# A change to a kernel

A Trainium2 kernel in raw Bass. Each change is traced through the code before it is run; then its result is given, and at the end why.

## The inputs

From the reference program:

~~~python
kernel_name = 'mk_adj_preln_d4_adj_r2_0abb9e'
~~~

The reference program's inputs, by name, type and shape:

~~~text
x: float32 [2048, 128]
adj: float32 [2048, 2048]
L0_gnn_W: float32 [128, 128]
L0_gnn_b: float32 [128]
L1_gnn_W1: float32 [64, 128]
L1_gnn_W2: float32 [64, 64]
L1_gnn_W3: float32 [64, 128]
L1_gnn_U1: float32 [2, 128, 128]
L1_gnn_U2: float32 [2, 128, 128]
L1_gnn_ln_g: float32 [128]
L1_gnn_ln_b: float32 [128]
L2_gnn_W: float32 [128, 128]
L3_gnn_weight: float32 [128, 128]
L3_gnn_bias: float32 [128]
~~~

## The kernel

This version passes the check below. Parts that the changes do not touch are left out, as marked.

~~~python
from contextlib import ExitStack, contextmanager
import numpy as np
import concourse.bass as bass
from concourse import mybir
ALU = mybir.AluOpType
ACT = mybir.ActivationFunctionType
AX = mybir.AxisListType
F32 = mybir.dt.float32
I32 = mybir.dt.int32
U8 = mybir.dt.uint8
P = 128
N = 2048
NT = N // P
DA = 64
BK = 512
G = BK // P
NB = NT // G
STEPS = 2
TOP_P = 0.9
LN_EPS = 1e-5
# ... lines 21 to 27 left out
AHEAD = 7.0
ROUNDING = 2e-5
LEAN = 0.2
# ... lines 31 to 37 stand in the diff
TIE = 8
UNSURE = 4
WINDOW = 32
SETS = 8
# ... lines 42 to 45 left out
W1T, W3T, W2T, U1T, U2T, L2WT, L3WT = 0, 1, 2, 3, 5, 7, 8
B0, LNG, LNB, B3 = 0, 1, 2, 3
class Steps:
    def __init__(self, eng, sem):
        self.eng, self.sem, self.base, self.n = eng, sem, 0, 0
    def put(self, ins):
        ins.then_inc(self.sem, 1)
        self.n += 1
    def wait(self, back=0):
        self.eng.wait_ge(self.sem, self.base + self.n - back)
    def __call__(self, ins):
        self.put(ins)
        self.wait()
    def settle(self):
        self.eng.sem_inc(self.sem, 1)
        self.n += 1
    @contextmanager
    def loop(self, i, trips, each):
        at = self.base + self.n
        self.base, self.n = at + i * each, 0
        yield
        assert self.n == each, (self.n, each)
        self.base, self.n = at + trips * each, 0
def over(ap, shape):
    return ap.unsqueeze(2).to_broadcast(shape)
def gnn_kernel(nc, x, adj, W0, b0, W1, W2, W3, U1, U2, ln_g, ln_b, L2W, L3W, b3, out):
    x_rows = x.rearrange("(t p) c -> p t c", p=P)
# ... lines 73 to 79 stand in the diff
    with ExitStack() as ctx:
        def sb(name, shape, dt=F32):
            return ctx.enter_context(nc.sbuf_tensor(name, shape, dt))
        def sem(name):
            return ctx.enter_context(nc.semaphore(name))
        AT = sb("AT", [P, UNITS, NT, UNIT])
        row = AT[:, :, :, :].rearrange("p u j c -> p (u j c)").rearrange("p (r n) -> p r n", n=N)
        EA = sb("EA", [P, G, N])
        EB = row[:, 0:G, :]
        K = sb("K", [P, NT, P])
        hr = sb("hr", [P, NT, P])
        R = sb("R", [P, NT, P])
        XT = sb("XT", [P, N])
        XR = XT[:, :].rearrange("p (t c) -> p t c", c=P)
        keys = K[0:DA, :, :].rearrange("p t c -> p (t c)")
        wide_keys = K[:, :, :].rearrange("p t c -> p (t c)")
        ST = [sb(f"ST{i}", [P, BK]) for i in range(2)]
        T = sb("T", [P, G, P])
        WT = sb("WT", [P, 9, P])
# ... lines 99 to 108 stand in the diff
                for m in range(2)]
        lists = row[:, 9, 3 * BK:4 * BK]
        L, LS = [lists[:, m * G * WINDOW:(m + 1) * G * WINDOW].rearrange("p (k e) -> p k e", k=G) for m in range(2)]
        CUT, MK = [row[:, 9, m * BK + BK // 2:m * BK + BK // 2 + G * (WINDOW - 1)].rearrange("p (k e) -> p k e", k=G)
                   for m in (1, 2)]
        V, CU = [lists[:, BK // 2 + m * G * TOP:BK // 2 + (m + 1) * G * TOP].rearrange("p (k e) -> p k e", k=G)
                 for m in range(2)]
        junks = [row[:, 10, k * BK:(k + 1) * BK].bitcast(U8) for k in range(G)]
        xa_rows = row[:, 6, :].rearrange("p (t c) -> p t c", c=P)
        xaT = row[:, 7, :]
# ... lines 119 to 125 stand in the diff
        rs = sb("rs", [P, NT])
        nd = sb("nd", [P, NT])
        cs = sb("cs", [P, NT])
        es = sb("es", [P, NT])
        esc = sb("esc", [P, NT])
        Dn = sb("Dn", [P, NT])
        ri = sb("ri", [P, NT])
        ndr = sb("ndr", [P, NT])
        ex = sb("ex", [P, 2, 3 * NT])
        sm = sb("sm", [P, 6, G])
        negmax = sb("negmax", [P, 2, G])
        mxv = sb("mxv", [P, 2])
        Z = sb("Z", [P, 2, G])
# ... lines 139 to 143 left out
        soft, num, den, pa, pb, ahead, seen8, after, f_old = [se[:, m, :] for m in range(9)]
# ... lines 145 to 171 left out
        PS = ctx.enter_context(nc.psum_tensor("PS", [P, 8, BK], F32))
        def bank(b):
            return PS[:, b, :]
# ... lines 175 to 178 left out
        names = """in_x in_small ident_ok expo_ok wt_t wt_ok nat_sum nat_act at_t at_out pw_in pw_out h_ready h_t h_st
            s_mm s_out nd_ok deg_t deg_s deg_d1 deg_d2 y_ok ps_mm ps_st ps_t ps_u ps_row ps_z z_dma
            sums x1_ok late_in dve_steps act_steps pool_steps k_mm k_out t1_mm t1_out q_mm q_out
            logits_ok negmax_ok exp_ok round_steps kept_ok e_turned e_copied ex_mm ex_ok
# ... lines 183 to 189 stand in the diff
         k_mm, k_out, t1_mm, t1_out, q_mm, q_out, logits_ok, negmax_ok, exp_ok, round_steps,
         kept_ok, e_turned, e_copied, ex_mm, ex_ok, ex_turned, exT_ok, z_mm, z_ok,
# ... lines 192 to 198 stand in the diff
        x1_dma = [sem(f"x1_dma{i}") for i in range(NB)]
        at_back = [sem(f"at_back{i}") for i in range(NB)]
        out_done = [sem(f"out_done{i}") for i in range(2)]
        one_from = {"pe": (s_mm, h_t, ps_t, xc_mm, mx_mm, h3_t),
                    "act": (h_st, s_out, ps_st, mx_sb), "dve": (ps_row,)}
        def start_at_one(eng, name):
            for s in one_from[name]:
# ... lines 206 to 219 stand in the diff
            by_act = sum(summed_by_act(s) for s in range(t + 1))
            return (nat_act, by_act) if summed_by_act(t) else (nat_sum, t + 1 - by_act)
        def half(gi, k):
            return 4 * (k % 2) if gi in BOTH else 0
        def sums_by(gi, m=0):
            return 2 * ((2 * G - 1) * (gi - gi // NB - 1) + G * m)
        block = ctx.enter_context(nc.Block())
        raw = hr
        small = [(W0s, W0), (BC[:, B0, :], b0.unsqueeze(0).to_broadcast([P, P])), (raw[0:DA, 0, :], W1),
# ... lines 229 to 233 left out
        def _(sp):
            for s in range(G):
                sp.dma_start(EA[:, s, :], adj_tiles[:, s, :]).then_inc(nat_in[s], 16)
                if s == 0:
                    sp.dma_start(K[:, :, :], x_rows).then_inc(in_x, 16)
            for t in range(G, NT):
                done, count = row_sum_done(t - G)
                sp.wait_ge(at_t, 4 * (t - G + 1))
                sp.wait_ge(done, count)
                sp.dma_start(EA[:, t % G, :], adj_tiles[:, t, :]).then_inc(nat_in[t % G], 16)
            sp.wait_ge(deg_s, 1)
            sp.dma_start(deg_dram, ST[1][0:NT, 0:P]).then_inc(deg_d1, 16)
            sp.wait_ge(deg_d1, 16)
            sp.wait_ge(at_t, 4 * NT)
            sp.dma_start(EA[:, 3, :], deg_dram.rearrange("t p -> (t p)").unsqueeze(0).to_broadcast([P, N]))\
              .then_inc(deg_d2, 16)
            sp.wait_ge(at_out, 4 * NT + 4)
            with sp.Fori(0, UNITS) as u:
                sp.dma_start(keep_at[:, bass.ds(u, 1), :, :], AT[:, bass.ds(u, 1), :, :]).then_inc(at_saved, 16)
            for b in range(NB):
                sp.wait_ge(x1_ok, b + 1)
                sp.dma_start(keep_x1[:, b * G:(b + 1) * G, :], K[:, b * G:(b + 1) * G, :]).then_inc(x1_dma[b], 16)
# ... lines 256 to 275 stand in the diff
                sp.dma_start(natural(t), adj_tiles[:, t, :]).then_inc(natural_in(t)[0], 16)
            sp.wait_ge(exp_ok, 2 * NT)
# ... lines 278 to 307 stand in the diff
            for b in range(NB):
                sp.wait_ge(out_ok, b + 1)
# ... lines 310 to 313 left out
        def _(pool):
            pool.memset(ident[:, :], 0.0).then_inc(pool_steps, 1)
# ... lines 316 to 318 left out
            pool.memset(ex[:, 0, :], -0.5).then_inc(expo_ok, 1)
            pool.memset(ex[:, 1, :], 0.5).then_inc(expo_ok, 1)
            pool.wait_ge(ident_ok, 1)
            pool.wait_ge(expo_ok, 2)
            def power(dst, src, e, n, count):
                pool.wait_ge(pw_in, count)
                pool.tensor_tensor(dst, src, ex[:, e, 0:n], ALU.pow).then_inc(pw_out, 1)
# ... lines 326 to 338 left out
            pool.wait_ge(pw_out, n + NB - 1)
# ... lines 340 to 342 left out
            pool.wait_ge(zero_ok, NB - 1)
            pool.memset(ST[1][DA:P, :], 0.0).then_inc(zero_ok, 1)
            pool.wait_ge(zero_ok, NB)
            power(sm[:, 3, :], sm[:, 2, :], 0, G, n + NB)
            n += NB
            pool.wait_ge(pw_out, n)
            keys_zeroed(NB - 1, NB)
            pool.wait_ge(zero_ok, NB + 1)
            power(esc[:, :], cs[:, :], 1, NT, n + 1)
            n += 1
            for gi in range(STEPS * NB):
                pool.wait_ge(exp_ok, G * gi + G)
# ... lines 355 to 370 stand in the diff
            pool.wait_ge(bias_ok, 1)
            pool.tensor_tensor(hy[:, 5, :], hy[:, 2, :], ex[:, 1, 0:NT], ALU.pow).then_inc(roots_ok, 1)
            for c0, c1, done in ((G, NT, NT - G), (0, G, NT)):
                pool.wait_ge(h3_sq, done)
                pool.wait_ge(mx_sq, done)
                pool.tensor_tensor(hy[:, 3:5, c0:c1], hy[:, 0:2, c0:c1],
                                   ex[:, 1, 0:2 * (c1 - c0)].rearrange("p (a b) -> p a b", a=2), ALU.pow)\
                    .then_inc(roots_ok, 1)
            power(hy[:, 3, :], hy[:, 0, :], 1, NT, n + 1)
            n += 1
            for b in range(NB):
                pool.wait_ge(fin_sq, G * (b + 1))
# ... lines 383 to 385 left out
        def _(pe):
            def turn(dst, src):
                p = src.shape[0]
                return pe.transpose(dst, src, ident[0:p, 0:p])
            start_at_one(pe, "pe")
            pe.wait_ge(ident_ok, 1)
            with pe.Fori(0, NB) as i:
                for s in range(G):
# ... lines 394 to 407 left out
                    if s == 3:
# ... lines 409 to 414 left out
                        mm.then_inc(s_mm, 1)
# ... lines 416 to 422 left out
            turn(bank(6)[:, 0:P], raw[:, 8, :]).then_inc(wt_t, 1)
            pe.wait_ge(nd_ok, 1)
            turn(bank(2)[0:NT, 0:P], nd[:, :]).then_inc(deg_t, 1)
            def first_rows(b):
# ... lines 427 to 429 left out
                    pe.wait_ge(ps_row, 1 + b)
                for k in range(4):
# ... lines 432 to 438 stand in the diff
                    pe.wait_ge(un_st, u)
                    pe.wait_ge(un_row, min(u, UNITS))
                left = hr if p == 0 else Xf
                for j in range(NT):
                    if j % HALF == 0:
                        pe.wait_ge(slab_in[j // HALF], 16 * (u + 1))
                    mm = pe.matmul(bank(6)[:, 2 * P:4 * P], left[:, j, :], slab[:, j, :],
                                   start=(j == 0), stop=(j == NT - 1))
                    if j == HALF - 1:
                        mm.then_inc(un_half, 1)
                    if j == 0:
                        for k in range(2):
                            pe.matmul(bank(6)[:, (2 + k) * P:(3 + k) * P], left[:, 2 * c + k, :], ident[:, :],
# ... lines 452 to 458 stand in the diff
                    for k in range(2):
                        tr = turn(bank(6)[:, (2 + k) * P:(3 + k) * P], st[:, k * P:(k + 1) * P])
                    tr.then_inc(un_t, 1)
                if u > 0:
                    pe.wait_ge(un_z, u)
                for k in range(2):
                    mm = pe.matmul(bank(7)[:, (2 + k) * P:(3 + k) * P], st[:, k * P:(k + 1) * P], WT[:, U1T + p, :],
                                   start=True, stop=True)
                mm.then_inc(un_pr, 1)
# ... lines 468 to 540 left out
            def logits(step, g, k):
# ... lines 542 to 555 left out
                mm.then_inc(logits_ok, 1)
            def unit(step, g, u, early=False):
                pe.wait_ge(mean_ok, NB * step + (2 if early else min(g + 3, NB)))
                if step + g > 0:
                    pe.wait_ge(z_ok, G * (NB * step + g))
                unit_sums(u)
                unit_rows(u)
            def result_turned(step, g, k):
# ... lines 564 to 566 left out
                if c > 0:
                    pe.wait_ge(z_ok, c)
                pe.wait_ge(q_out, min(gi + 3, NB + 1 if step == 0 else 2 * NB))
                src = xa_rows[:, G * g + k, :] if step == 0 else T[:, k, :]
                turn(bank(7)[:, 0:P], src).then_inc(ex_turned, 1)
# ... lines 572 to 580 stand in the diff
                left = hr if step == 0 else xa_rows
                if k == 0:
                    pe.wait_ge(kept_ok, gi + 1)
                    pe.wait_ge(mean_ok, min(gi + 3, NB * (step + 1)))
                    pe.wait_ge(un_st, units_by(gi + 1))
                    pe.wait_ge(un_z, units_by(gi + 1))
                c = G * gi + k
                def turns(b):
                    u = 4 * c + b
                    if u > 1:
                        pe.wait_ge(e_copied, u - 1)
                    elif u == 0:
                        pe.wait_ge(ps_st, 1 + NB)
                    for n in range(4):
                        j = 4 * b + n
                        tr = turn(bank(4 + b % 2)[:, n * P:(n + 1) * P], cands[k][:, j * P:(j + 1) * P])
                    tr.then_inc(e_turned, 1)
                def mults(b):
                    u = 4 * c + b
                    pe.wait_ge(e_copied, u + 1)
                    if b == 0 and c > 0:
                        pe.wait_ge(ex_ok, c)
                    for n in range(4):
                        j = 4 * b + n
                        mm = pe.matmul(bank(6)[:, 0:P], stg[b % 2][:, n * P:(n + 1) * P], left[:, j, :],
                                       start=(j == 0), stop=(j == NT - 1))
                    mm.then_inc(ex_mm, 1)
                turns(0)
                turns(1)
                if k > 0:
                    result_turned(step, g, k - 1)
                if between:
                    between()
                mults(0)
                if k > 0:
                    projected(step, g, k - 1)
                turns(2)
                mults(1)
                turns(3)
                mults(2)
                mults(3)
# ... lines 622 to 627 stand in the diff
                          start=True, stop=True).then_inc(k_mm, 1)
            for step in range(STEPS):
                if step == 0:
                    pe.wait_ge(q_out, 1)
                    pe.wait_ge(zero_ok, NB)
# ... lines 633 to 640 left out
                    pe.wait_ge(zero_ok, NB + 1)
# ... lines 642 to 662 left out
                for g in range(NB):
                    more = g < NB - 1
                    if step == 0 and not more:
                        pe.wait_ge(exp_ok, NT)
# ... lines 667 to 669 left out
                    if g > 0 and more:
                        logits(step, g + 1, 1)
# ... lines 672 to 677 stand in the diff
                            if k < UNITS_IN[NB * step]:
                                unit(step, 0, units_by(NB * step) + k, True)
# ... lines 680 to 686 left out
                if step == 0:
                    later_keys(2)
                    pe.wait_ge(q_out, NB + 1)
                    for n in range(3):
                        pe.wait_ge(k_out, NB + n + 1)
# ... lines 692 to 720 stand in the diff
                for k in range(4):
                    mm = pe.matmul(bank(4 + n)[:, k * P:(k + 1) * P], ST[n % 2][:, k * P:(k + 1) * P],
                                   WT[:, L2WT, :], start=True, stop=True)
                mm.then_inc(m_t, 1)
            def own_part(b):
                for k in range(4):
                    mm = pe.matmul(bank(b)[:, k * P:(k + 1) * P], XT[:, (b * G + k) * P:(b * G + k + 1) * P],
                                   WT[:, L2WT, :], start=True, stop=True)
                mm.then_inc(hw_mm, 1)
            def combined(i, part):
                q = i % 2
                if part == 0:
                    pe.wait_ge(ps_st, 1 + NB + i + 1)
                    pe.wait_ge(ps_row, 1 + NB + i)
                    for k in range(4):
                        tr = turn(bank(6)[:, k * P:(k + 1) * P], ST[q][:, k * P:(k + 1) * P])
                    tr.then_inc(ps_t, 1)
                elif part == 1:
                    pe.wait_ge(h3_ok, i + 1)
                    pe.wait_ge(x2_ok, NB)
                    for k in range(4):
                        tr = turn(bank(1)[:, k * P:(k + 1) * P], h3_rows[q][:, k, :])
                    tr.then_inc(h3_t, 1)
                else:
                    pe.wait_ge(h3_st, 1 + i)
                    pe.wait_ge(mx_sb, 1 + i)
                    for k in range(4):
                        mm = pe.matmul(bank(2)[:, k * P:(k + 1) * P], hs[:, k * P:(k + 1) * P], WT[:, L3WT, :],
                                       start=True, stop=True)
                    mm.then_inc(mx_mm, 1)
            PARTS = {1: 0, 11: 1, 14: 2}
# ... lines 752 to 758 stand in the diff
                    mm = pe.matmul(halves(4 + i % 2), R[:, j, :], AT[:, 2 * b:2 * b + 2, j, :],
                                   start=(j == 0), stop=(j == NT - 1))
# ... lines 761 to 764 left out
                mm.then_inc(ps_mm, 1)
            for part in range(3):
                combined(NB - 1, part)
            def last_rows(b):
                q = b % 2
                pe.wait_ge(ps_st, 1 + 2 * NB + b + 1)
                if b > 1:
                    pe.wait_ge(ps_row, 1 + 2 * NB + b - 1)
                    pe.wait_ge(fin_sq, G * (b - 1))
# ... lines 774 to 788 left out
        def _(act):
            def settle():
                act.sem_inc(act_steps, 1)
            def copy(dst, src):
                return act.activation(dst, src, ACT.Copy)
# ... lines 794 to 862 left out
            copy(ST[1][0:DA, :], bank(7)[0:DA, :]).then_inc(q_out, 1)
# ... lines 864 to 869 left out
            def queries(step, g):
                gi = NB * step + g
                act.wait_ge(t1_mm, gi + 1)
                copy(ST[0][0:DA, :], bank(7)[0:DA, :]).then_inc(t1_out, 1)
                act.wait_ge(q_mm, gi + 1)
                copy(ST[1][0:DA, :], bank(7)[0:DA, :]).then_inc(q_out, 1)
            def unit_sums(u):
                act.wait_ge(un_half, 2 * u + 2)
                if u > 1:
# ... lines 879 to 885 stand in the diff
                        j = 2 * c + k
                        o = act.activation(Xf[:, j, :], bank(6)[:, (2 + k) * P:(3 + k) * P], ACT.Copy,
# ... lines 888 to 898 stand in the diff
                unit_sums(u)
                unit_rows(u)
            def exponential(step, g, k):
                gi = NB * step + g
                E = EA if g % 2 == 0 else EB
                if k == 0 and gi > 1:
                    act.wait_ge(root_ok, gi - 1)
                    act.wait_ge(kept_ok, gi - 1)
                if k == 0 and gi == 1:
                    act.wait_ge(at_saved, 16 * UNITS)
                act.wait_ge(negmax_ok, G * gi + k + 1)
                b = half(gi, k)
                act.activation(E[:, k, :], PS[:, b:b + 4, :].rearrange("p a b -> p (a b)"), ACT.Exp,
                               bias=negmax[:, g % 2, k:k + 1],
                               accum_out=Z[:, g % 2, k:k + 1]).then_inc(exp_ok, 1)
# ... lines 914 to 925 left out
            def sums_below(step, g, m, tiles):
# ... lines 927 to 930 left out
                act.wait_ge(th_ok, 2 * (gi - gi // NB - 1) + m + 1)
                n += 2 * tiles[0]
                for k in tiles:
                    for f, func in enumerate((ACT.Relu, ACT.Sign)):
                        if n > 1:
                            act.wait_ge(sum_ok, n - 1)
                        act.activation(act_junk[f], E[:, k, :], func, scale=-1.0, bias=th[:, k:k + 1],
                                       accum_out=below[:, f, k:k + 1]).then_inc(sum_ok, 1)
                        n += 1
            def attend(step, g, k, between=None):
                gi = NB * step + g
                def result_out(k):
                    c = G * gi + k
                    act.wait_ge(ex_turned, c + 1)
# ... lines 945 to 951 stand in the diff
                    act.wait_ge(e_turned, u + 1)
                    if u > 1:
                        act.wait_ge(ex_mm, u - 1)
                    copy(stg[b % 2], bank(4 + b % 2)).then_inc(e_copied, 1)
                    if b == 1 and k > 0:
                        result_out(k - 1)
# ... lines 958 to 969 stand in the diff
                for k in range(G):
                    exponential(step, 0, k)
# ... lines 972 to 974 left out
                for g in range(NB):
                    last = sum(UNITS_IN[:NB * step + g + 1])
                    more = g < NB - 1
# ... lines 978 to 982 left out
                    if more:
                        exponential(step, g + 1, 0)
                    elif step == 0:
# ... lines 986 to 994 stand in the diff
                            exponential(step, g + 1, k + 1)
                        if g == 0:
# ... lines 997 to 1001 left out
                    if more:
# ... lines 1003 to 1006 left out
                        sums_below(step, g + 1, 1, (2,))
                    while u < last:
# ... lines 1009 to 1014 stand in the diff
                act.wait_ge(h2_t, b + 1)
                copy(XT[:, b * BK:(b + 1) * BK], bank(4 + b)).then_inc(h2_st, 1)
            for n in range(NB):
                act.wait_ge(m_mm, NT)
                if n > 1:
                    act.wait_ge(m_t, n - 1)
                copy(ST[n % 2][:, :], bank(n)).then_inc(m_st, 1)
            act.wait_ge(m_t, NB)
            for i in range(NB + 1):
                if i > 0:
# ... lines 1025 to 1028 left out
                    copy(hs, bank(1)).then_inc(h3_st, 1)
# ... lines 1030 to 1068 left out
        def _(dve):
            v = Steps(dve, dve_steps)
            GP = [P, G, P]
            def tt(o, x0, x1, op):
                return dve.tensor_tensor(o, x0, x1, op)
            def ts(o, x0, s1, op1, s2=None, op2=None):
                return dve.tensor_scalar(o, x0, s1, s2, op1, op2) if op2 is not None else \
                    dve.tensor_scalar(o, x0, s1, None, op1)
            def stt(o, x0, s, op0, x1, op1, **k):
                return dve.scalar_tensor_tensor(out=o, in0=x0, scalar=s, in1=x1, op0=op0, op1=op1, **k)
# ... lines 1079 to 1251 left out
                def put(self, ins):
                    ins.then_inc(self.sem, 1)
                    self.n += 1
# ... lines 1255 to 1488 left out
            def group(E, gi, left):
# ... lines 1490 to 1502 left out
                for k in range(G):
                    if gi > 0:
                        dve.wait_ge(e_turned, 4 * (G * (gi - 1) + k + 1))
                    under(v, E, q.th, k, accum_out=Lw[:, k:k + 1])
# ... lines 1507 to 1509 left out
                    for s in range(SETS):
                        if s == SETS // 2 and k < 2:
# ... lines 1512 to 1518 stand in the diff
                if left > 1:
                    logit_mean(gi + 2)
                v.wait()
                v.put(total(seen8, tops[0][:, :, TOP - 1:SETS * TOP:TOP], ALU.max))
                for m in range(WINDOW // TOP):
                    if m > 0:
                        for k in range(G):
                            v.put(dve.match_replace(tops[m % 2][:, k, :], L[:, k, (m - 1) * TOP:m * TOP],
                                                    tops[(m - 1) % 2][:, k, :], 0.0))
# ... lines 1528 to 1562 left out
            for step in range(STEPS):
# ... lines 1564 to 1569 left out
                if step == 0:
                    dve.wait_ge(at_saved, 16 * UNITS)
# ... lines 1572 to 1579 stand in the diff
                return slice(b * G, (b + 1) * G)
            def mean_of():
                v.wait()
                v(ts(sm[:, 1, :], sm[:, 0, :], 1.0 / P, ALU.mult))
            def squared(x0, scratch, q):
                for k in range(G):
                    v.put(stt(scratch[:, k, :], x0[:, k, :], 1.0, ALU.mult, x0[:, k, :], ALU.mult,
                              accum_out=sm[:, 0, k:k + 1]))
# ... lines 1588 to 1606 stand in the diff
                for t in range(b * G, (b + 1) * G):
                    v.put(stt(K[:, t, :], K[:, t, :], 1.0, ALU.mult, R[:, t, :], ALU.add,
                              accum_out=sm[:, 0, t % G:t % G + 1]))
                mean_of()
# ... lines 1611 to 1631 stand in the diff
                dve.sem_inc(y_ok, 1)
            for i in range(NB):
                b = ORDER[i]
                dve.wait_ge(hw_mm, i + 1)
                v(stt(K[:, tiles(b), :], rows(b), 1.0 / 9.0, ALU.mult, K[:, tiles(b), :], ALU.add))
                dve.sem_inc(x2_ok, 1)
            Ub = U[:, 0:G, :]
            v(tt(Ub[:, 0, :], BC[:, B3, :], BC[:, B3, :], ALU.mult))
            v(total(mxv[:, 0:1], Ub[:, 0, :]))
            v(dve.tensor_copy(hy[:, 2, :], mxv[:, 0:1].to_broadcast([P, NT])))
            dve.sem_inc(bias_ok, 1)
# ... lines 1643 to 1792 left out
~~~

## The check

Each version is built for the chip and then run in the instruction-level simulator with its race detector on. The run must end, and the outputs must be finite and agree with the reference within bounds. A version can fail by a data race, a semaphore race, a deadlock, NaN or inf, wrong values, a read of memory that it has not written, or a refusal by the build. The simulator fills memory that was never written with NaN and refuses most reads of bytes that still belong to an earlier tile.

## Change 1, to the kernel above

~~~diff
--- before.py
+++ after.py
@@ -31,7 +31,6 @@
 UNIT = 2 * P
 UNITS = N // UNIT
 UNITS_IN = (4, 2, 2, 0, 4, 2, 2, 0)
-COLUMNS = tuple(range(8)) + (0, 1, 3, 4, 5, 6, 7, 2)
 HALF = NT // 2
 ABOVE = 1.0001
 TOP = 8
@@ -73,7 +72,6 @@
     out_rows = out.rearrange("(t p) c -> p t c", p=P)
     adj_tiles = adj.rearrange("(t p) j -> p t j", p=P)
     keep_x1 = nc.dram_tensor("keep_x1", [N, P], F32).ap().rearrange("(t p) c -> p t c", p=P)
-    keep_z = nc.dram_tensor("keep_z", [N, P], F32).ap().rearrange("(t p) c -> p t c", p=P)
     keep_at = nc.dram_tensor("keep_at", [UNITS * P, NT * UNIT], F32).ap()\
         .rearrange("(u p) (j c) -> p u j c", p=P, c=UNIT)
     deg_dram = nc.dram_tensor("keep_degrees", [NT, P], F32).ap()
@@ -99,10 +97,10 @@
         BC = sb("BC", [P, 4, P])
         ident = sb("ident", [P, P])
         W0s = XT[:, 0:P]
-        cands = [row[:, 12 + k, :] for k in range(G)]
+        cands = [row[:, r, :] for r in (4, 5, 12, 13)]
         tied = row[:, 10, :]
         act_junk = [row[:, 8, 3 * BK:4 * BK].bitcast(U8), BC[:, :, :].rearrange("p m c -> p (m c)").bitcast(U8)]
-        slab = AT[:, 2, :, :]
+        slab = AT[:, UNITS - 1, :, :]
         Xf = row[:, 11, :].rearrange("p (t c) -> p t c", c=P)
         unit_st = [row[:, 8, 2 * BK + q * UNIT:2 * BK + (q + 1) * UNIT] for q in range(2)]
         tops = [row[:, 9, (m + 1) * BK:(m + 1) * BK + SETS * G * TOP].rearrange("p (k e) -> p k e", k=G)
@@ -119,7 +117,6 @@
         stg = [row[:, 8, i * BK:(i + 1) * BK] for i in range(2)]
         xa2T = row[:, 9, 0:BK]
         M = EA[:, 2, :].rearrange("p (t c) -> p t c", c=P)
-        z1r = EA[:, 3, :].rearrange("p (t c) -> p t c", c=P)
         xs = EA[:, 1, 0:BK]
         hs = EA[:, 1, BK:2 * BK]
         U = EA[:, 0, :].rearrange("p (t c) -> p t c", c=P)
@@ -183,7 +180,8 @@
             ex_turned exT_ok z_mm z_ok m_mm h2_ok m_st m_t xc_ok xc_t xc_st xc_mm h3_ok h3_t h3_st
             mx_mm mx_sb af_in af_out out_ok bc_dma root_ok z_summed h3_sq mx_sq
             sure_steps ksum_ok mean_mm mean_ok lnz_ok gap_ok guess_steps guess_ok
-            cs_ok at_saved un_half un_st un_t un_row un_pr un_z th_ok sum_ok roots_ok fin_sq bias_ok h2_t h2_st hw_mm x2_ok zero_ok"""
+            cs_ok at_saved un_half un_st un_t un_row un_pr un_z th_ok sum_ok roots_ok fin_sq bias_ok h2_t h2_st hw_mm x2_ok zero_ok
+            ln_steps ln_sq ln_var ln_pow ln_root ln_y ln_t ln_ts ln_x ln_x2 h2_act diag_ok"""
         (in_x, in_small, ident_ok, expo_ok, wt_t, wt_ok, nat_sum, nat_act, at_t, at_out, pw_in, pw_out,
          h_ready, h_t, h_st, s_mm, s_out, nd_ok, deg_t, deg_s, deg_d1, deg_d2, y_ok, ps_mm, ps_st,
          ps_t, ps_u, ps_row, ps_z, z_dma, sums, x1_ok, late_in, dve_steps, act_steps, pool_steps,
@@ -192,7 +190,8 @@
          m_mm, h2_ok, m_st, m_t, xc_ok, xc_t, xc_st, xc_mm, h3_ok, h3_t, h3_st, mx_mm, mx_sb, af_in,
          af_out, out_ok, bc_dma, root_ok, z_summed, h3_sq, mx_sq, sure_steps,
          ksum_ok, mean_mm, mean_ok, lnz_ok, gap_ok, guess_steps, guess_ok,
-         cs_ok, at_saved, un_half, un_st, un_t, un_row, un_pr, un_z, th_ok, sum_ok, roots_ok, fin_sq, bias_ok, h2_t, h2_st, hw_mm, x2_ok, zero_ok) = [sem(n) for n in names.split()]
+         cs_ok, at_saved, un_half, un_st, un_t, un_row, un_pr, un_z, th_ok, sum_ok, roots_ok, fin_sq, bias_ok, h2_t, h2_st, hw_mm, x2_ok, zero_ok,
+         ln_steps, ln_sq, ln_var, ln_pow, ln_root, ln_y, ln_t, ln_ts, ln_x, ln_x2, h2_act, diag_ok) = [sem(n) for n in names.split()]
         slab_in = [sem(f"slab_in{i}") for i in range(2)]
         nat_in = [sem(f"nat_in{i}") for i in range(G)]
         nat_eb = [sem(f"nat_eb{i}") for i in range(G)]
@@ -206,14 +205,17 @@
                 eng.sem_inc(s, 1)
         BOTH = (0, NB)
         MEANS = P
-        LN_ROOTS = 5 * NB + 3
+        LN_ROOTS = 3 * NB + 5
+        AHEAD_BLOCKS = NB - 1
+        RING = G * AHEAD_BLOCKS
+        LN_ORDER = ((0, 0), (1, 0), (0, 1), (1, 1), (2, 0), (2, 1))
         ORDER = (1, 2, 3, 0)
         def natural(t):
-            s = t % (2 * G)
-            return EA[:, s, :] if s < G else EB[:, s - G, :]
+            return EA[:, t % G, :] if t < RING else EB[:, t % G, :]
         def natural_in(t):
-            s = t % (2 * G)
-            return (nat_in[s], 16 * (NB + 1 + t // (2 * G))) if s < G else (nat_eb[s - G], 16 * (1 + t // (2 * G)))
+            return (nat_in[t % G], 16 * (NB + 1 + t // G)) if t < RING else (nat_eb[t % G], 16)
+        def normed_at(b, second):
+            return LN_ORDER.index((b, second)) + 1
         def summed_by_act(t):
             return t % (2 * G) == 2 * G - 1
         def row_sum_done(t):
@@ -256,20 +258,12 @@
             sp.wait_ge(at_saved, 16 * UNITS)
             sp.wait_ge(cs_ok, 1)
             sp.wait_ge(ps_mm, NB)
-            for u in range(2 * UNITS + 1):
-                if u < 2 * UNITS:
-                    c = COLUMNS[u]
-                    for h in range(2):
-                        if u > 0:
-                            sp.wait_ge(un_half, 2 * u + h - 1)
-                        sp.dma_start(slab[:, h * HALF:(h + 1) * HALF, :], keep_at[:, c, h * HALF:(h + 1) * HALF, :])\
-                          .then_inc(slab_in[h], 16)
-                if 0 < u <= UNITS:
-                    c = u - 1
-                    q = c % 2
-                    sp.wait_ge(un_z, u)
-                    sp.dma_start(keep_z[:, 2 * c:2 * c + 2, :], T[:, 2 * q:2 * q + 2, :]).then_inc(z_dma, 16)
-            sp.wait_ge(z_dma, UNITS * 16)
+            for u in range(2 * UNITS):
+                for h in range(2):
+                    if u > 0:
+                        sp.wait_ge(un_half, 2 * u + h - 1)
+                    sp.dma_start(slab[:, h * HALF:(h + 1) * HALF, :], keep_at[:, u % UNITS, h * HALF:(h + 1) * HALF, :])\
+                      .then_inc(slab_in[h], 16)
             def back(u):
                 sp.dma_start(AT[:, u, :, :], keep_at[:, u, :, :]).then_inc(at_back[u // 2], 16)
             def natural_load(t):
@@ -278,30 +272,21 @@
             for b in range(NB):
                 sp.wait_ge(x1_dma[b], 16)
             sp.dma_start(K[:, :, :], keep_x1).then_inc(late_in, 16)
-            sp.wait_ge(kept_ok, 2 * NB - 1)
-            sp.dma_start(z1r, keep_z).then_inc(late_in, 16)
-            for t in range(G):
-                if t == G - 1:
-                    sp.wait_ge(z_summed, 1)
-                natural_load(t)
             sp.wait_ge(sum_ok, sums_by(2 * NB - 1, 1) + 2 * (G - 1))
             for n, src in ((1, ln_g), (2, ln_b), (3, b3)):
                 sp.dma_start(BC[:, n, :], src.unsqueeze(0).to_broadcast([P, P])).then_inc(bc_dma, 16)
+            sp.wait_ge(kept_ok, 2 * NB - 1)
+            for t in range(RING):
+                if t >= G:
+                    sp.wait_ge(m_mm, t - G + 1)
+                natural_load(t)
             sp.wait_ge(kept_ok, 2 * NB)
-            for t in range(G, 2 * G):
+            for t in range(RING, NT):
                 natural_load(t)
             back(5)
-            for t in range(2 * G, 3 * G):
-                sp.wait_ge(m_mm, t - 2 * G + 1)
-                natural_load(t)
             sp.wait_ge(z_ok, 2 * NT)
-            for t, u in ((12, 3), (14, 4)):
+            for u in (3, 2, 4, 6):
                 back(u)
-                for s in range(2):
-                    sp.wait_ge(m_mm, t + s - 2 * G + 1)
-                    natural_load(t + s)
-            back(6)
-            back(7)
             sp.wait_ge(m_mm, NT)
             back(0)
             back(1)
@@ -355,16 +340,23 @@
                 if gi > 1:
                     pool.wait_ge(kept_ok, gi - 1)
                 pool.tensor_tensor(sZ[:, gi % 2, :], Z[:, gi % 2, :], ex[:, 1, 0:G], ALU.pow).then_inc(root_ok, 1)
-                if gi == 2 * NB - 1:
-                    pool.wait_ge(late_in, 2 * 16)
-                    pool.wait_ge(un_z, 2 * UNITS)
-                    pool.tensor_tensor(XR, XR, z1r, ALU.add).then_inc(z_summed, 1)
-                    pool.wait_ge(z_summed, 1)
-                    pool.tensor_tensor(XR, XR, hr[:, :, :], ALU.add).then_inc(z_summed, 1)
-            with pool.Fori(0, NB) as i:
-                for q in range(2):
-                    power(sm[:, 3 + 2 * q, :], sm[:, 2 + 2 * q, :], 0, G, n + 1 + q + 2 * i)
-            n += 2 * NB
+            pool.wait_ge(root_ok, 2 * NB)
+            pool.wait_ge(bc_dma, 3 * 16)
+            pool.wait_ge(un_z, 2 * UNITS)
+            pool.tensor_tensor(WT[:, U1T, :], ident[:, :], BC[:, LNG, :], ALU.mult).then_inc(diag_ok, 1)
+            pool.wait_ge(diag_ok, 1)
+            for i, (b, second) in enumerate(LN_ORDER):
+                bt = slice(b * G, (b + 1) * G)
+                pool.wait_ge(ln_sq, G * (i + 1))
+                pool.tensor_scalar(nd[:, bt], nd[:, bt], 1.0 / P, LN_EPS, ALU.mult, ALU.add).then_inc(ln_var, 1)
+                pool.wait_ge(ln_var, i + 1)
+                pool.tensor_tensor(es[:, bt], nd[:, bt], ex[:, 0, 0:G], ALU.pow).then_inc(ln_pow, 1)
+                pool.wait_ge(ln_pow, i + 1)
+                pool.tensor_tensor(ri[:, bt], Dn[:, bt], es[:, bt], ALU.mult).then_inc(ln_root, 1)
+                pool.wait_ge(ln_root, i + 1)
+            for q in range(2):
+                power(sm[:, 3 + 2 * q, :], sm[:, 2 + 2 * q, :], 0, G, n + 1 + q)
+            n += 2
             with pool.Fori(0, NB) as i:
                 power(sm[:, 3, :], sm[:, 2, :], 0, G, n + 1 + i)
             n += NB
@@ -432,7 +424,7 @@
                     tr = turn(bank(6)[:, k * P:(k + 1) * P], ST[q][:, k * P:(k + 1) * P])
                 tr.then_inc(ps_t, 1)
             def unit_sums(u):
-                p, c = u // UNITS, COLUMNS[u]
+                p, c = u // UNITS, u % UNITS
                 if u == UNITS:
                     pe.wait_ge(un_row, UNITS)
                 if u > 0:
@@ -452,7 +444,7 @@
                                       start=False, stop=False)
                 mm.then_inc(un_half, 1)
             def unit_rows(u):
-                p, c = u // UNITS, COLUMNS[u]
+                p, c = u // UNITS, u % UNITS
                 st = unit_st[u % 2]
                 pe.wait_ge(un_st, u + 1)
                 if p == 0:
@@ -572,9 +564,10 @@
             def projected(step, g, k):
                 pe.wait_ge(exT_ok, G * (NB * step + g) + k + 1)
                 aT = xaT[:, (G * g + k) * P:(G * g + k + 1) * P] if step == 0 else xa2T[:, k * P:(k + 1) * P]
-                mm = pe.matmul(bank(7)[:, P:2 * P], aT, WT[:, U2T + step, :], start=True, stop=(step == 0))
-                if step == 1:
-                    mm = pe.matmul(bank(7)[:, P:2 * P], ident[:, :], R[:, G * g + k, :], start=False, stop=True)
+                pe.matmul(bank(7)[:, P:2 * P], aT, WT[:, U2T + step, :], start=True, stop=False)
+                pe.matmul(bank(7)[:, P:2 * P], ident[:, :], R[:, G * g + k, :], start=False, stop=False)
+                mm = pe.matmul(bank(7)[:, P:2 * P], ident[:, :], (hr if step == 0 else XR)[:, G * g + k, :],
+                               start=False, stop=True)
                 mm.then_inc(z_mm, 1)
             def attend(step, g, k, between=None):
                 gi = NB * step + g
@@ -622,6 +615,42 @@
                 if k == G - 1:
                     result_turned(step, g, k)
                     projected(step, g, k)
+            def rows_turned(b, h):
+                pe.wait_ge(ln_y, G * (b + 1))
+                if b + h > 0:
+                    pe.wait_ge(ln_ts, 2 * b + h)
+                for k in range(2):
+                    tr = turn(bank(7)[:, (2 + k) * P:(3 + k) * P], R[:, G * b + 2 * h + k, :])
+                tr.then_inc(ln_t, 1)
+            def rows_summed(b, h):
+                pe.wait_ge(ln_ts, 2 * b + h + 1)
+                if b + h > 0:
+                    pe.wait_ge(ln_x2, 2 * (2 * b + h))
+                else:
+                    pe.wait_ge(late_in, 16)
+                    pe.wait_ge(bc_dma, 3 * 16)
+                    pe.wait_ge(diag_ok, 1)
+                for k in range(2):
+                    to = bank(6)[:, (2 + k) * P:(3 + k) * P]
+                    pe.matmul(to, ST[0][:, (2 * h + k) * P:(2 * h + k + 1) * P], WT[:, U1T, :], start=True, stop=False)
+                    pe.matmul(to, ident[:, :], K[:, G * b + 2 * h + k, :], start=False, stop=False)
+                    mm = pe.matmul(to, ident[:, :], BC[:, LNB, :], start=False, stop=True)
+                mm.then_inc(ln_x, 1)
+            def multiplied(t):
+                here, count = natural_in(t)
+                pe.wait_ge(here, count)
+                if t < RING:
+                    pe.wait_ge(h2_act, G * (t // G + 1))
+                else:
+                    pe.wait_ge(h2_ok, 1)
+                for n in range(4):
+                    mm = pe.matmul(bank(n), hr[:, t, :], natural(t)[:, n * BK:(n + 1) * BK],
+                                   start=(t == 0), stop=(t == NT - 1))
+                mm.then_inc(m_mm, 1)
+            def blocks_ahead(k):
+                if k > 0:
+                    rows_summed((k - 1) // 2, (k - 1) % 2)
+                rows_turned(k // 2, k % 2)
             def later_keys(n):
                 pe.wait_ge(exT_ok, G * (n + 1))
                 pe.matmul(bank(n)[0:DA, :], WT[:, W3T, 0:DA], xaT[:, n * BK:(n + 1) * BK],
@@ -672,6 +701,10 @@
                     for k in range(G):
                         if g > 0:
                             attend(step, g - 1, k, (lambda: logits(step, g + 1, k + 1)) if more and 0 < k < G - 1 else None)
+                            if step == 1 and not more:
+                                if k == 0:
+                                    pe.wait_ge(exp_ok, 2 * NT)
+                                blocks_ahead(k)
                         else:
                             if k > 0:
                                 logits(step, 1, k)
@@ -692,29 +725,30 @@
                         logit_part(0, n)
                     for k in range(G):
                         attend(0, NB - 1, k)
-            def multiplied(t):
-                here, count = natural_in(t)
-                pe.wait_ge(here, count)
-                pe.wait_ge(h2_ok, t // G + 1)
-                for n in range(4):
-                    mm = pe.matmul(bank(n), hr[:, t, :], natural(t)[:, n * BK:(n + 1) * BK],
-                                   start=(t == 0), stop=(t == NT - 1))
-                mm.then_inc(m_mm, 1)
-            def two_products(t):
+            rows_summed(1, 1)
+            for t in range(G):
                 multiplied(t)
-                multiplied(t + 1)
-            pe.wait_ge(exp_ok, 2 * NT)
+            for h in range(2):
+                rows_turned(2, h)
+                rows_summed(2, h)
+            for t in range(G, 2 * G + 2):
+                multiplied(t)
             for k in range(G):
-                attend(1, NB - 1, k, (lambda: two_products(2 * (k - 2))) if k > 1 else None)
-            for b in range(NB):
-                if b > 0:
-                    for t in range(b * G, (b + 1) * G):
-                        multiplied(t)
-                if b == 0:
-                    pe.wait_ge(z_ok, 2 * NT)
+                attend(1, NB - 1, k)
+            def h2_turned(b):
                 for k in range(4):
                     tr = turn(bank(4 + b)[:, k * P:(k + 1) * P], hr[:, b * G + k, :])
                 tr.then_inc(h2_t, 1)
+            pe.wait_ge(z_ok, 2 * NT)
+            pe.wait_ge(h2_act, RING)
+            for b in range(AHEAD_BLOCKS):
+                h2_turned(b)
+            for t in range(2 * G + 2, RING):
+                multiplied(t)
+            pe.wait_ge(h2_ok, 1)
+            h2_turned(NB - 1)
+            for t in range(RING, NT):
+                multiplied(t)
             for n in range(NB):
                 pe.wait_ge(m_st, n + 1)
                 pe.wait_ge(h2_st, n + 1)
@@ -752,7 +786,7 @@
             for i in range(NB):
                 b = ORDER[i]
                 pe.wait_ge(ps_st, 1 + NB + i - 1)
-                pe.wait_ge(at_back[b], 16 if b == 1 else 32)
+                pe.wait_ge(at_back[b], 16 if b == NB - 1 else 32)
                 for j in range(NT):
                     if i == 0 and j % G == 0:
                         pe.wait_ge(y_ok, NB + 1 + j // G)
@@ -879,7 +913,7 @@
                     act.wait_ge(un_pr, u - 1)
                 copy(unit_st[u % 2], bank(6)[:, 2 * P:4 * P]).then_inc(un_st, 1)
             def unit_rows(u):
-                p, c = u // UNITS, COLUMNS[u]
+                p, c = u // UNITS, u % UNITS
                 if p == 0:
                     act.wait_ge(un_t, u + 1)
                     for k in range(2):
@@ -888,11 +922,9 @@
                                            scale=ri[:, j:j + 1])
                     o.then_inc(un_row, 1)
                 act.wait_ge(un_pr, u + 1)
-                if p == 0 and u > 1:
-                    act.wait_ge(z_dma, 16 * (u - 1))
                 for k in range(2):
                     j = 2 * c + k
-                    o = act.activation(T[:, 2 * (u % 2) + k, :] if p == 0 else XR[:, j, :], bank(7)[:, (2 + k) * P:(3 + k) * P], ACT.Copy,
+                    o = act.activation((R if p == 0 else XR)[:, j, :], bank(7)[:, (2 + k) * P:(3 + k) * P], ACT.Copy,
                                        scale=ri[:, j:j + 1])
                 o.then_inc(un_z, 1)
             def unit(u):
@@ -945,7 +977,12 @@
                     dst = xaT[:, (G * g + k) * P:(G * g + k + 1) * P] if step == 0 else xa2T[:, k * P:(k + 1) * P]
                     copy(dst, bank(7)[:, 0:P]).then_inc(exT_ok, 1)
                     act.wait_ge(z_mm, c + 1)
-                    copy(R[:, G * g + k, :], bank(7)[:, P:2 * P]).then_inc(z_ok, 1)
+                    t = G * g + k
+                    if step == 0:
+                        copy(R[:, t, :], bank(7)[:, P:2 * P]).then_inc(z_ok, 1)
+                    else:
+                        act.activation(R[:, t, :], bank(7)[:, P:2 * P], ACT.Copy, accum_out=rs[:, t:t + 1])\
+                           .then_inc(z_ok, 1)
                 c = G * gi + k
                 for b in range(4):
                     u = 4 * c + b
@@ -958,12 +995,67 @@
                     if b == 1 and between:
                         between()
                 act.wait_ge(ex_mm, 4 * c + 4)
-                if step == 1 and g == 0 and k == 0:
-                    act.wait_ge(z_dma, UNITS * 16)
                 dst = xa_rows[:, G * g + k, :] if step == 0 else T[:, k, :]
                 act.activation(dst, bank(6)[:, 0:P], ACT.Copy, scale=rS[:, g % 2, k:k + 1]).then_inc(ex_ok, 1)
                 if k == G - 1:
                     result_out(k)
+            w = Steps(act, ln_steps)
+            def squared_rows(b, src):
+                bt = slice(b * G, (b + 1) * G)
+                w(act.activation(Dn[:, bt], rs[:, bt], ACT.Copy, scale=-1.0 / P))
+                for k in range(G):
+                    t = b * G + k
+                    act.activation(ST[1][:, k * P:(k + 1) * P], src[:, t, :], ACT.Square, bias=Dn[:, t:t + 1],
+                                   accum_out=nd[:, t:t + 1]).then_inc(ln_sq, 1)
+            def first_norm(b):
+                act.wait_ge(z_ok, NT + G * (b + 1))
+                if b > 0:
+                    act.wait_ge(ln_sq, G * (normed_at(b, 0) - 1))
+                squared_rows(b, R)
+            def first_scaled(b):
+                act.wait_ge(ln_root, normed_at(b, 0))
+                for k in range(G):
+                    t = b * G + k
+                    act.activation(R[:, t, :], R[:, t, :], ACT.Identity, scale=es[:, t:t + 1], bias=ri[:, t:t + 1])\
+                       .then_inc(ln_y, 1)
+            def turned_out(b, h):
+                act.wait_ge(ln_t, 2 * b + h + 1)
+                if b > 0:
+                    act.wait_ge(ln_x, 2 * (b - 1) + h + 1)
+                copy(ST[0][:, 2 * h * P:2 * (h + 1) * P], bank(7)[:, 2 * P:4 * P]).then_inc(ln_ts, 1)
+            def summed_out(b, h):
+                act.wait_ge(ln_x, 2 * b + h + 1)
+                for k in range(2):
+                    t = b * G + 2 * h + k
+                    act.activation(K[:, t, :], bank(6)[:, (2 + k) * P:(3 + k) * P], ACT.Copy,
+                                   accum_out=rs[:, t:t + 1]).then_inc(ln_x2, 1)
+            def second_norm(b):
+                act.wait_ge(ln_x2, G * (b + 1))
+                act.wait_ge(ln_sq, G * (normed_at(b, 1) - 1))
+                squared_rows(b, K)
+            def second_scaled(b):
+                act.wait_ge(ln_root, normed_at(b, 1))
+                for k in range(G):
+                    t = b * G + k
+                    act.activation(hr[:, t, :], K[:, t, :], ACT.Relu, scale=es[:, t:t + 1], bias=ri[:, t:t + 1])\
+                       .then_inc(h2_act, 1)
+            def blocks_ahead(k):
+                if k == 0:
+                    first_scaled(0)
+                    turned_out(0, 0)
+                    first_norm(1)
+                elif k == 1:
+                    summed_out(0, 0)
+                    turned_out(0, 1)
+                    first_scaled(1)
+                elif k == 2:
+                    summed_out(0, 1)
+                    turned_out(1, 0)
+                    second_norm(0)
+                else:
+                    summed_out(1, 0)
+                    turned_out(1, 1)
+                    second_scaled(0)
             for step in range(STEPS):
                 if step == 1:
                     keys_of(1, 3)
@@ -986,9 +1078,14 @@
                         keys_of(1, 0)
                         keys_of(1, 1)
                         queries(1, 0)
+                    if step == 1 and not more:
+                        act.wait_ge(un_z, 2 * UNITS)
+                        first_norm(0)
                     for k in range(G):
                         if g > 0:
                             attend(step, g - 1, k, (lambda: guess(step, g + 1)) if more and k == G - 1 else None)
+                            if step == 1 and not more:
+                                blocks_ahead(k)
                         if g == 0 and k > 0:
                             exponential(step, 1, k)
                         if g > 0 and more and k < G - 1:
@@ -1009,6 +1106,17 @@
                         unit_next()
                 if step == 0:
                     keys_of(1, 2)
+                else:
+                    summed_out(1, 1)
+                    second_norm(1)
+                    first_norm(2)
+                    second_scaled(1)
+                    first_scaled(2)
+                    for h in range(2):
+                        turned_out(2, h)
+                        summed_out(2, h)
+                    second_norm(2)
+                    second_scaled(2)
                 for k in range(G):
                     attend(step, NB - 1, k)
             for b in range(NB):
@@ -1512,7 +1620,7 @@
                             next_max(k + 2)
                         if s == SETS // 2 and k == 2 and left > 0:
                             guess_gap(gi + 1)
-                        v.put(dve.max(tops[0][:, k, s * TOP:(s + 1) * TOP], cands[k][:, s:N:SETS]))
+                        v.put(dve.max(tops[0][:, k, s * TOP:(s + 1) * TOP], cands[k][:, s * N // SETS:(s + 1) * N // SETS]))
                     if k == 2 and left > 0:
                         guess_first(gi + 1)
                         dve.sem_inc(th_ok, 1)
@@ -1572,8 +1680,8 @@
                     dve.wait_ge(ps_mm, NB)
                 for g in range(NB):
                     group(EA if g % 2 == 0 else EB, NB * step + g, NB - 1 - g)
-            dve.wait_ge(late_in, 2 * 16)
-            dve.wait_ge(z_summed, 2)
+            dve.wait_ge(late_in, 16)
+            dve.wait_ge(h2_act, RING)
             dve.wait_ge(bc_dma, 3 * 16)
             sq = [ST[q][:, :].rearrange("p (k c) -> p k c", c=P) for q in range(2)]
             def tiles(b):
@@ -1588,19 +1696,15 @@
                 v.wait()
                 v(ts(sm[:, 2 + 2 * q, :], sm[:, 0, :], 1.0 / P, ALU.mult, LN_EPS, ALU.add))
                 dve.sem_inc(pw_in, 1)
-            def norm_a(b):
-                dve.wait_ge(z_ok, NT + G * (b + 1))
-                for t in range(b * G, (b + 1) * G):
-                    v.put(stt(R[:, t, :], R[:, t, :], 1.0, ALU.mult, XR[:, t, :], ALU.add,
-                              accum_out=sm[:, 0, t % G:t % G + 1]))
-                mean_of()
             def norm_b(b):
+                v(tt(K[:, tiles(b), :], K[:, tiles(b), :], BC[:, LNB, :].unsqueeze(1).to_broadcast(GP), ALU.add))
+                dve.wait_ge(z_ok, 2 * NT)
+                v(ts(sm[:, 1, :], rs[:, tiles(b)], 1.0 / P, ALU.mult))
                 Rb = R[:, tiles(b), :]
                 v(tt(Rb, Rb, over(sm[:, 1, :], GP), ALU.subtract))
                 squared(Rb, sq[0], 0)
-                v(tt(K[:, tiles(b), :], K[:, tiles(b), :], BC[:, LNB, :].unsqueeze(1).to_broadcast(GP), ALU.add))
             def norm_c(b):
-                dve.wait_ge(pw_out, n + 1 + 2 * b)
+                dve.wait_ge(pw_out, n + 1)
                 for t in range(b * G, (b + 1) * G):
                     v.put(stt(R[:, t, :], R[:, t, :], sm[:, 3, t % G:t % G + 1], ALU.mult, BC[:, LNG, :], ALU.mult))
                 v.wait()
@@ -1611,21 +1715,15 @@
                 v(tt(hr[:, tiles(b), :], K[:, tiles(b), :], over(sm[:, 1, :], GP), ALU.subtract))
                 squared(hr[:, tiles(b), :], sq[1], 1)
             def norm_d(b):
-                dve.wait_ge(pw_out, n + 2 + 2 * b)
+                dve.wait_ge(pw_out, n + 2)
                 for t in range(b * G, (b + 1) * G):
                     v.put(ts(hr[:, t, :], hr[:, t, :], sm[:, 5, t % G:t % G + 1], ALU.mult, 0.0, ALU.max))
                 v.wait()
                 dve.sem_inc(h2_ok, 1)
-            norm_a(0)
-            for b in range(NB):
-                norm_b(b)
-                norm_c(b)
-                if b < NB - 2:
-                    norm_a(b + 1)
-                norm_d(b)
-                if b == NB - 2:
-                    norm_a(b + 1)
-            n += 2 * NB
+            norm_b(NB - 1)
+            norm_c(NB - 1)
+            norm_d(NB - 1)
+            n += 2
             for b in range(NB):
                 dve.wait_ge(m_t, b + 1)
                 v(tt(R[:, tiles(b), :], rows(4 + b), over(esc[:, tiles(b)], GP), ALU.mult))
~~~

### Trace

1. The hunks, in order.
 - COLUMNS and `keep_z` go. `cands` takes rows 4, 5, 12, 13 of `row`; `slab` moves to unit 7 of AT; `z1r` goes.
 - Twelve `ln_*`, `h2_act`, `diag_ok` semaphores arrive.
 - `natural` uses EA for t < 12 and EB for t = 12..15. LN_ROOTS becomes 17.
 - SP: units load in plain order, the z stores go, and loads and `back` calls are reordered.
 - Pool: the XR sums go; a diagonal goes to WT[:, U1T, :]; six rounds of LN roots use nd, es, ri, Dn.
 - PE: `projected` adds R and hr or XR; `rows_turned` (bank 7, columns 2P:4P), `rows_summed` (bank 6, columns 2P:4P), `multiplied` and `blocks_ahead` are new; h2 turns move; the `at_back` count changes.
 - Act: units write R or XR; z carries `accum_out`; the LN functions are added around `attend`.
 - DVE: `max` reads contiguous sets; only block 3 is normed there.

2. AT layout. A partition holds 8*16*256 = 32768 floats, so unit u is rows 2u and 2u+1. The old slab was rows 4, 5 and the old `cands` rows 12..15. The new slab is rows 14, 15 and the new `cands` are rows 4, 5, 12, 13. EB is rows 0..3; rows 6..11 hold the other buffers. These are disjoint. SP still waits for `at_saved` and `ps_mm` before filling unit 7, and DVE waits for `at_saved`.

3. Does AT come back whole? The last slab is u = 15, column 7, already in its own place. `back` covers 5, 3, 2, 4, 6, 0, 1. So `at_back[3]` gets 16 and the others 32, as `16 if b == NB - 1 else 32` asks. `back(3)`, `back(2)`, `back(4)` and `back(6)` follow `z_ok` 32, after the attends. This closes.

4. Counts of `nat_in`. The first pass makes four loads per slot, 64. Tile 0 needs 16*5 = 80, tile 4 needs 96, tile 11 needs 112; tile 12 needs 16 on `nat_eb[0]`. A reload of a slot waits for `m_mm` t-3, which follows the previous tile's wait. This closes. LN_ROOTS loses 2*NB-2 = 6: 23-6 = 17, matching the pool's two remaining powers.

5. z. In step 0 `projected` adds R, written by unit 2g+k//2, and hr. `attend` waits `un_z, units_by(gi + 1)`: 6 units for gi 0, 8 for gi 1, enough for the tiles. In step 1, units_by(5) is 12, so XR tiles 0..7 exist; later groups have more. The act copy to R follows `z_mm`. This closes.

6. LN progress. `ln_sq` is posted in the order (0,0), (1,0), (0,1), (1,1), (2,0), (2,1), which is LN_ORDER. Pool needs `bc_dma` 48, held until `sum_ok` reaches 2*(35+4)+6 = 84, all the sums; these come on Act before g = 3. Act `turned_out(0,0)` needs `ln_t` 1, posted by PE after attend(1,2,0). `summed_out(0,0)` on Act follows attend k = 1, and PE posts `ln_x` 1 after attend k = 1. Trips k = 2 and 3 pair the same way; block 2 alternates. No cycle appears. `multiplied(9)` needs `h2_act` 12, from `second_scaled(2)`, which waits on none of it.

7. Accumulation bits. `rows_summed` uses start=True in bank 6, which also holds the `mults` sum in columns 0:P. `blocks_ahead(k)` is called only after `attend` has issued `mults(3)`, so no open group is cut. Bank 7 groups in `projected` are also unbroken.

8. Is each bank free of another engine when the new PE writes arrive? The Trainium skill's PSUM page says that two engines on one bank × quadrant at once collide even at disjoint columns. Bank 6, step 1, g = 3, k = 1: PE issues `mults(3)` into bank(6)[:, 0:P], posting `ex_mm`. Act then does `act.wait_ge(ex_mm, 4 * c + 4)` and `act.activation(dst, bank(6)[:, 0:P], ...)`, posting `ex_ok` c+1.

9. PE, straight after `mults(3)`, enters `blocks_ahead(1)`, that is `rows_summed(0, 0)`. Its waits are `ln_ts` 1, `late_in` 16, `bc_dma` 48 and `diag_ok` 1. `ln_ts` 1 is posted by `turned_out(0, 0)` in Act's `blocks_ahead(0)`, before Act's attend for k = 1. The other three do not come from that Act read. So PE may write bank(6)[:, 2P:4P] while Act reads bank(6)[:, 0:P]. No wait on `ex_ok` c+1 lies between; `mults(0)` waits only for `ex_ok` c.

10. Does k = 2 repeat it? `rows_summed(0, 1)` waits `ln_ts` 2 and `ln_x2` 2, both from Act's `blocks_ahead(1)`, again before Act's attend for k = 2. Unordered again. For k = 3 the tail `projected(step, g, k)` waits for `exT_ok` of this tile, which Act posts after the ex read, so that one is ordered.

11. Bank 7: after `rows_turned(0, 0)` Act reads columns 2P:4P in `turned_out(0, 0)`. PE goes on to attend k = 1: `turns(0)` and `turns(1)` need `e_copied` 4c-1 and 4c, already posted in the previous tile. `result_turned(0)` then writes bank(7)[:, 0:P]; its printed waits, `z_ok` c and `q_out`, are met earlier. Three lines there are left out, so this one is only possible. In contrast `rows_turned(0, 1)` follows `mults(3)`, whose `e_copied` wait comes after `result_out(0)`, so its bank 7 write is ordered against that read.

12. Did the older code rely on such overlap? `unit` waits for `z_ok` of the previous group, and `attend` at k == 0 waits for `un_st` and `un_z`, though units use columns 2P:4P and attends 0:2P. Those waits keep Act's reads and PE's writes of banks 6 and 7 apart; `rows_summed(0, 0)` and `rows_summed(0, 1)` carry no equivalent.

13. Remaining places. `max` over eight contiguous ranges of 256 covers every candidate once. WT[:, U1T, :] is rewritten after `un_z` 16, and step 1 units use U1T+1. BC is loaded after all sums through `act_junk`. DVE takes ST after `h2_act` 12, past Act's last scratch use. es, ri and Dn are rewritten for a block's second norm only after `ln_x2`, behind the first scaling. These close.

14. Forecast: the first fault met is the unordered PE write and Act read of bank 6 at k = 1 of step 1, g = 3, with the bank 7 pair of step 11 just before it if the hidden lines do not order it. Both touch disjoint columns, so a check by bytes alone would let them pass; by bank it is a conflict. A data race of the PSUM bank kind is the most likely result; everything else traced closes.

Verdict before the run: it fails with a data race (chance of passing: 37 in 100).

### Result

The version failed with a data race.

~~~text
PsumBankConflict: PSUM bank conflict (core 0): Activation READ(PS) and the earlier PE WRITE(PS) both use PSUM bank 7, partitions 0-31, and nothing orders them: the earlier instruction is PE instruction #1821 and engine Activation is only synchronized with PE instructions through #1812.
Prior Instruction I-2732 :  PE Matmult wait:S[q_out]>=8 out=[dt.float32@PS_set+3584:[[4096, 128], [1, 128]]] in=[dt.float32@ident_set:[[128, 128], [1, 128]], dt.float32@T_set:[[512, 128], [1, 128]]] start_tensor_calc=True stop_tensor_calc=True is_transpose=True tile_size=(128, 128) tile_position=(0, 0)  update:S[ex_turned]++1
Current Instruction I-4817 : ACT Activation wait:S[ln_t]>=1 out=[dt.float32@ST0_set:[[512, 128], [1, 256]]] in=[dt.float32@PS_set+3840:[[4096, 128], [1, 256]], 0, 1, 0] func=ActivationFunctionType.Copy  update:S[ln_ts]++1
~~~

## Trying a fix

Step 11 names this pair: PE #1821 is `result_turned` of tile 0 (offset 3584, bank 7); Activation's `ln_t` >= 1 read is `turned_out(0, 0)`. Steps 9 and 10 give bank 6's pairs. `rows_turned(1, 1)` likewise lacks order behind `result_out(3)`. Waits on `ex_ok`, `z_ok`, `ln_ts` supply it.

~~~diff
--- before.py
+++ after.py
@@ -649,7 +649,11 @@
                 mm.then_inc(m_mm, 1)
             def blocks_ahead(k):
+                c = G * (2 * NB - 2) + k
+                pe.wait_ge(ex_ok, c + 1)
+                pe.wait_ge(z_ok, c + 1 if k == G - 1 else c)
                 if k > 0:
                     rows_summed((k - 1) // 2, (k - 1) % 2)
                 rows_turned(k // 2, k % 2)
+                pe.wait_ge(ln_ts, k + 1)
             def later_keys(n):
                 pe.wait_ge(exT_ok, G * (n + 1))
~~~

`ex_ok` 25 to 28 puts bank 6's reads before `rows_summed`; `z_ok` 24, 25, 26 and 28 puts bank 7's result reads before `rows_turned`; `ln_ts` 1 to 4 ends each `turned_out` before the next tile's PE writes. Act reaches every increment from work PE has already posted, so no cycle appears. The main risk is a later fault that the first one hid, perhaps in left-out lines. Chance of passing: 77 in 100.

The patched version passed the check.

The run shows the reported conflict gone; on a chip the patched version was not run. The patch cures it, but orders more than needed: `z_ok` 24 to 26 and `ex_ok` 25 and 28 add nothing (`blocks_ahead(0)` calls no `rows_summed`), `ln_ts` 4 repeats the first wait of `rows_summed(1, 1)`, and the `ln_ts` wait also holds back `turns(0)` and `turns(1)` in banks 4 and 5. The forecast's "each `turned_out`" is false: `ln_ts` 1 to 4 covers four of six; block 2 relies on its own waits. No run tested the added waits singly.

## Why change 1 failed

One bank × quadrant belongs to one engine at a time, whatever columns are touched: the message applies that rule, and it stands in the Trainium skill's PSUM page. By that page overlapping accesses raise `PSUM_COLLISION` and colliding reads mostly return wrong data. Before the change the unit reads of bank 7, columns 2P:4P, were fenced by `un_z` in `attend` at k == 0; the first three `turned_out` reads had no such fence before the next `result_turned`.

The trace in hindsight. Step 11 decided it: it named the reported pair but called it "only possible", because three lines of `result_turned` are left out. The message settles that those lines do not order it.

Step 5 is false in "6 units for gi 0, 8 for gi 1". Its own `units_by(5)` of 12 makes `units_by(1)` 4 and `units_by(2)` 6. Groups 0 and 1 need 2 and 4 units, so its closing holds. Step 1 lists `multiplied` as new, but the diff only moves that function up and changes its wait, from `h2_ok` alone to `h2_act` for t < RING.

Steps 8 to 10 describe a second conflict, on bank 6, that the printed lines support. The first run stopped before it. The patched version orders it by `ex_ok`, and no run showed it alone. The trace overlooked `rows_turned(1, 1)` against Act's `result_out(3)`, which `z_ok` 28 now orders.

To carry over. When new PE work is slotted between existing tiles and uses spare columns of their PSUM banks, check every access by another engine to the same bank and quadrant, whatever its columns, against the PE writes there before and after it, and find the waits that order them.
